# Embedding gathers, bilinear field-pair interactions and a three-layer scoring tower

A Trainium2 kernel in raw Bass, and a series of changes to it. Each change is traced through the code, then its result is given.

Pool gathers the embedding rows of 32 fields. ACT doubles each field into rows_twice, PE transposes it into tr_ps, ACT keeps it in e_pair, and from field 1 on ACT and the DVE split it into e_hi and e_lo. PE then walks 136 units of one or two pair blocks, multiplying kernel tiles from the k_split ring with e_hi and e_lo into three t_ps slots. The DVE, or Pool through t_copy on some later units, multiplies each result with e_pair into seven prod slots, and PE sums the products through a selector matmul into z_ps, which ACT copies out per chunk for the dense tower. Counting semaphores order every engine: each names an event (t_done, prod_done, summed, e_lo_done, doubled and so on), and a wait gives the count at which a slot is full or free.

## The inputs

The reference program's inputs, by name, type and shape:

~~~text
dense_ctx: float32 [512, 16]
ids: int32 [512, 32]
tbl_0: float32 [1250, 64]
tbl_1: float32 [12500, 64]
tbl_2: float32 [1250, 64]
tbl_3: float32 [1250, 64]
tbl_4: float32 [1000, 64]
tbl_5: float32 [1250, 64]
tbl_6: float32 [12500, 64]
tbl_7: float32 [1000, 64]
tbl_8: float32 [1000, 64]
tbl_9: float32 [12500, 64]
tbl_10: float32 [12500, 64]
tbl_11: float32 [125000, 64]
tbl_12: float32 [125000, 64]
tbl_13: float32 [125000, 64]
tbl_14: float32 [12500, 64]
tbl_15: float32 [1250, 64]
tbl_16: float32 [1000, 64]
tbl_17: float32 [1250, 64]
tbl_18: float32 [1250, 64]
tbl_19: float32 [1250, 64]
tbl_20: float32 [12500, 64]
tbl_21: float32 [12500, 64]
tbl_22: float32 [1250, 64]
tbl_23: float32 [1250, 64]
tbl_24: float32 [1250, 64]
tbl_25: float32 [1000, 64]
tbl_26: float32 [1250, 64]
tbl_27: float32 [1250, 64]
tbl_28: float32 [1250, 64]
tbl_29: float32 [1000, 64]
tbl_30: float32 [1250, 64]
tbl_31: float32 [1000, 64]
W_top1: float32 [512, 512]
b_top1: float32 [512]
W_top2: float32 [512, 256]
b_top2: float32 [256]
W_top3: float32 [256, 1]
L0_rec_kernel: float32 [64, 496, 64]
~~~

## The kernel

This version passes the check below.

~~~python
from contextlib import ExitStack
import numpy as np
import concourse.bass as bass
from concourse import mybir
from concourse.alu_op_type import AluOpType as ALU
F32, F32R, I32 = mybir.dt.float32, mybir.dt.float32r, mybir.dt.int32
ACT = mybir.ActivationFunctionType
P = 128
BATCH, FIELDS, EMBED = 512, 32, 64
DENSE, HID1, HID2 = 16, 512, 256
NB = BATCH // P
GROUPS = FIELDS // 2
PSUM_BANKS, BANK = 8, 512
BLOCKS = [(j, pair) for j in range(1, FIELDS) for pair in range((j + 1) // 2)]
NBLOCKS = len(BLOCKS)
UNIT = 2
UNITS = [(j, pair, min(UNIT, (j + 1) // 2 - pair)) for j in range(1, FIELDS)
         for pair in range(0, (j + 1) // 2, UNIT)]
NUNITS = len(UNITS)
FIRST_BLOCK = [sum(u[2] for u in UNITS[:k]) for k in range(NUNITS + 1)]
UNITS_THROUGH = [sum(u[0] <= j for u in UNITS) for j in range(FIELDS)]
CHUNK = 64
CHUNKS = NBLOCKS // CHUNK
STRIPS = 4
SEL_W = 62
K_GROUP = 16
K_GROUPS = NBLOCKS // K_GROUP
K_STAGES = 3
K_RING = 8
ROW_RING = 16
M_RING = 3
T_RING = 3
COPY_RING = 2
P_RING = 7
LAG = 3
LO_LAG = 1
EARLY = 5
def unit_of_block(t):
    return next(k for k in range(NUNITS) if FIRST_BLOCK[k + 1] > t)
OPERANDS_AFTER, LO_AFTER = {-1: [0, 1]}, {-1: [0, 1]}
for _f in range(2, FIELDS):
    _last = UNITS_THROUGH[_f - 1] - 1
    _first = UNITS_THROUGH[_f - 2]
    OPERANDS_AFTER.setdefault(_last if _f <= EARLY else _first, []).append(_f)
    LO_AFTER.setdefault(_last if _f <= EARLY else min(_first + LO_LAG, _last), []).append(_f)
SPLIT_AFTER = {-1: [0, 1]}
for _g in range(2, K_GROUPS):
    _at = UNITS_THROUGH[_g - 1] - 1 if _g < K_RING else unit_of_block(K_GROUP * (_g - K_RING + 1) + 8)
    SPLIT_AFTER.setdefault(_at, []).append(_g)
GATHERED = 22
def on_pool(k):
    return UNITS[k][0] >= GATHERED and k % 4 == 3
def pool_units(k):
    return sum(on_pool(i) for i in range(k + 1))
def dve_units(k):
    return k + 1 - pool_units(k)
def tower(nc, ids, tables, kernel_t, consts, w1, dense_t, b1, w2, b2, w3, y):
    ctx = ExitStack()
    with ctx:
        def sb(name, shape, dt=F32):
            return ctx.enter_context(nc.sbuf_tensor(name, shape, dt))
        def ps(name, shape):
            return ctx.enter_context(nc.psum_tensor(name, shape, F32))
        def sem(name):
            return ctx.enter_context(nc.semaphore(name))
        idx = sb("idx", [P, FIELDS * NB], I32)
        rows = sb("rows", [P, ROW_RING, NB, EMBED])
        const = sb("const", [P, P + SEL_W])
        identity, selector = const[:, 0:P], const[:, P:P + SEL_W]
        rows_twice = sb("rows_twice", [P, 2, NB, 2, EMBED])
        e_pair = sb("e_pair", [P, GROUPS, BATCH])
        e_hi = sb("e_hi", [P, M_RING, BATCH], F32R)
        e_lo = sb("e_lo", [P, M_RING, BATCH], F32R)
        k_stage = sb("k_stage", [P, K_STAGES, K_GROUP // 2, P])
        k_split = sb("k_split", [P, K_RING * K_GROUP // 2, 2, P], F32R)
        t_copy = sb("t_copy", [P, COPY_RING, UNIT * BATCH])
        prod = sb("prod", [P, P_RING, UNIT * BATCH])
        z_sb = sb("z_sb", [P, CHUNKS, BATCH])
        dense_sb = sb("dense_sb", [P, BATCH])
        w1_sb = sb("w1_sb", [P, CHUNKS + 1, HID1])
        w2_sb = sb("w2_sb", [P, HID1 // P, HID2])
        w3_sb = sb("w3_sb", [P, HID2 // P])
        b1_sb = sb("b1_sb", [P, HID1 // P])
        b2_sb = sb("b2_sb", [P, HID2 // P])
        h1_sb = rows[:, 0:8].rearrange("p (m f) t e -> p m (f t e)", m=4)
        h2_sb = rows[:, 8:12].rearrange("p (m f) t e -> p m (f t e)", m=2)
        y_sb = rows[0:1, 12:14].rearrange("p f t e -> p (f t e)")
        t_ps = ps("t_ps", [P, T_RING * UNIT, BANK])
        tr_ps = ps("tr_ps", [P, NB, P])
        z_ps = ps("z_ps", [P, BANK])
        ids_arrived = sem("ids_arrived")
        const_arrived = sem("const_arrived")
        weights_arrived = sem("weights_arrived")
        rows_arrived = [sem(f"rows_arrived_{f}") for f in range(FIELDS)]
        k_arrived = [sem(f"k_arrived_{s}") for s in range(K_STAGES)]
        k_hi_done = sem("k_hi_done")
        k_lo_done = sem("k_lo_done")
        doubled = sem("doubled")
        transposed = sem("transposed")
        e_hi_done = sem("e_hi_done")
        e_pair_done = sem("e_pair_done")
        e_lo_done = sem("e_lo_done")
        t_done = sem("t_done")
        t_copied = sem("t_copied")
        prod_done = sem("prod_done")
        pool_prod_done = sem("pool_prod_done")
        summed = sem("summed")
        z_done = sem("z_done")
        h1_ready, h1_act = sem("h1_ready"), sem("h1_act")
        h2_ready, h2_act = sem("h2_ready"), sem("h2_act")
        y_ready, y_done, y_stored = sem("y_ready"), sem("y_done"), sem("y_stored")
        block = ctx.enter_context(nc.Block())
        def halves(g):
            ring = (g % K_RING) * (K_GROUP // 2)
            at = slice(ring, ring + K_GROUP // 2)
            return g % K_STAGES, at, ((slice(0, 64), slice(64, 128), 0), (slice(64, 128), slice(0, 64), 1))
        def wait_for_sum(engine, k):
            if k >= P_RING:
                engine.wait_ge(summed, -(-FIRST_BLOCK[k - P_RING + 1] // STRIPS))
        def freed_units(g):
            return unit_of_block(K_GROUP * (g - K_RING + 1) - 1) + 1
        @block.sync
        def _(sp):
            sp.dma_start(idx[:], ids).then_inc(ids_arrived, 16)
            sp.dma_start(const[:], consts).then_inc(const_arrived, 16)
            for g in range(K_GROUPS):
                if g >= K_STAGES:
                    sp.wait_ge(k_lo_done, 2 * (g - K_STAGES + 1))
                n = K_GROUP // 2
                sp.dma_start(k_stage[:, g % K_STAGES], kernel_t[:, g * n:(g + 1) * n, :]).then_inc(
                    k_arrived[g % K_STAGES], 16)
                if g == K_STAGES:
                    for dst, src in ((w1_sb, w1), (w2_sb, w2), (w3_sb, w3), (b1_sb, b1), (b2_sb, b2),
                                     (dense_sb, dense_t)):
                        sp.dma_start(dst[:], src).then_inc(weights_arrived, 16)
            sp.wait_ge(y_done, 1)
            sp.dma_start(y, y_sb).then_inc(y_stored, 16)
            sp.wait_ge(y_stored, 16)
        @block.gpsimd
        def _(pool):
            pool.wait_ge(ids_arrived, 16)
            for f in range(FIELDS):
                if f >= ROW_RING:
                    pool.wait_ge(doubled, f - ROW_RING + 1)
                for t in range(NB):
                    at = f * NB + t
                    nc.gpsimd.indirect_dma_start(
                        out=rows[:, f % ROW_RING, t, :], out_offset=None, in_=tables[f],
                        in_offset=bass.IndirectOffsetOnAxis(ap=idx[:, at:at + 1], axis=0),
                    ).then_inc(rows_arrived[f], 16)
            for f in range(FIELDS):
                pool.wait_ge(rows_arrived[f], 16 * NB)
            for k in range(NUNITS):
                if on_pool(k):
                    j, pair, n = UNITS[k]
                    pool.wait_ge(t_copied, pool_units(k))
                    wait_for_sum(pool, k)
                    nc.gpsimd.tensor_tensor(
                        prod[:, k % P_RING, 0:n * BATCH], t_copy[:, pool_units(k) % COPY_RING, 0:n * BATCH],
                        e_pair[:, pair:pair + n, :].rearrange("p n b -> p (n b)"), ALU.mult).then_inc(
                            pool_prod_done, 1)
        @block.scalar
        def _(act):
            def double(f):
                act.wait_ge(rows_arrived[f], 16 * NB)
                if f >= 2:
                    act.wait_ge(transposed, f - 1)
                nc.scalar.copy(rows_twice[:, f % 2],
                               rows[:, f % ROW_RING].unsqueeze(2).broadcast_to([P, NB, 2, EMBED])).then_inc(doubled, 1)
            def operands(f):
                act.wait_ge(transposed, f + 1)
                half = slice(64 * (f % 2), 64 * (f % 2) + 64)
                nc.scalar.copy(e_pair[half, f // 2, :], tr_ps[half].rearrange("p t b -> p (t b)")).then_inc(
                    e_pair_done, 1)
                if f >= 1:
                    if f > M_RING:
                        act.wait_ge(t_done, UNITS_THROUGH[f - M_RING])
                    nc.scalar.copy(e_hi[:, f % M_RING, :], tr_ps[:].rearrange("p t b -> p (t b)")).then_inc(
                        e_hi_done, 1)
                if f + 1 < FIELDS:
                    double(f + 1)
            def split(g):
                stage, at, parts = halves(g)
                act.wait_ge(k_arrived[stage], 16 * (g // K_STAGES + 1))
                if g >= K_RING:
                    act.wait_ge(t_done, freed_units(g))
                for here, _, col in parts:
                    nc.scalar.copy(k_split[here, at, col, :], k_stage[here, stage]).then_inc(k_hi_done, 1)
            double(0)
            for k in range(-1, NUNITS):
                if k >= 0 and on_pool(k):
                    n = UNITS[k][2]
                    bank = UNIT * (k % T_RING)
                    act.wait_ge(t_done, k + 1)
                    if pool_units(k) > COPY_RING:
                        act.wait_ge(pool_prod_done, pool_units(k) - COPY_RING)
                    nc.scalar.copy(t_copy[:, pool_units(k) % COPY_RING, 0:n * BATCH],
                                   t_ps[:, bank:bank + n, :].rearrange("p n b -> p (n b)")).then_inc(t_copied, 1)
                for g in SPLIT_AFTER.get(k, ()):
                    split(g)
                for f in OPERANDS_AFTER.get(k, ()):
                    operands(f)
                done = FIRST_BLOCK[max(k - LAG, 0)] // CHUNK
                before = FIRST_BLOCK[max(k - 1 - LAG, 0)] // CHUNK
                for c in range(before, done):
                    act.wait_ge(summed, (c + 1) * CHUNK // STRIPS)
                    nc.scalar.copy(z_sb[:, c, :], z_ps[:]).then_inc(z_done, 1)
            act.wait_ge(summed, NBLOCKS // STRIPS)
            nc.scalar.copy(z_sb[:, CHUNKS - 1, :], z_ps[:]).then_inc(z_done, 1)
            act.wait_ge(weights_arrived, 16 * 6)
            for m in range(0, HID1 // P, 2):
                act.wait_ge(h1_ready, m + 1)
                nc.scalar.activation(h1_sb[:, m, :], t_ps[:, m, :], ACT.Relu, bias=b1_sb[:, m:m + 1]).then_inc(
                    h1_act, 1)
            act.wait_ge(h2_ready, 1)
            nc.scalar.activation(h2_sb[:, 0, :], t_ps[:, 4, :], ACT.Relu, bias=b2_sb[:, 0:1]).then_inc(h2_act, 1)
            act.wait_ge(y_ready, 1)
            nc.scalar.copy(y_sb, z_ps[0:1, :]).then_inc(y_done, 1)
        @block.vector
        def _(dve):
            def operands(f):
                if f >= 1:
                    dve.wait_ge(e_hi_done, f)
                    nc.vector.tensor_tensor(
                        e_lo[:, f % M_RING, :], tr_ps[:].rearrange("p t b -> p (t b)"),
                        e_hi[:, f % M_RING, :].bitcast(F32), ALU.subtract).then_inc(e_lo_done, 1)
            def split(g):
                stage, at, parts = halves(g)
                for n, (here, there, col) in enumerate(parts):
                    dve.wait_ge(k_hi_done, 2 * g + n + 1)
                    nc.vector.tensor_tensor(k_split[there, at, col, :], k_stage[here, stage],
                                            k_split[here, at, col, :].bitcast(F32),
                                            ALU.subtract).then_inc(k_lo_done, 1)
            for k in range(-1, NUNITS):
                if k >= 0 and not on_pool(k):
                    j, pair, n = UNITS[k]
                    if pair + n == (j + 1) // 2 or pair == 0:
                        dve.wait_ge(e_pair_done, min(2 * (pair + n), j + 1))
                    wait_for_sum(dve, k)
                    dve.wait_ge(t_done, k + 1)
                    bank = UNIT * (k % T_RING)
                    nc.vector.tensor_tensor(
                        prod[:, k % P_RING, 0:n * BATCH], t_ps[:, bank:bank + n, :].rearrange("p n b -> p (n b)"),
                        e_pair[:, pair:pair + n, :].rearrange("p n b -> p (n b)"), ALU.mult).then_inc(prod_done, 1)
                for f in LO_AFTER.get(k, ()):
                    operands(f)
                for g in SPLIT_AFTER.get(k, ()):
                    split(g)
            dve.wait_ge(weights_arrived, 16 * 6)
            for m in range(1, HID1 // P, 2):
                dve.wait_ge(h1_ready, m + 1)
                nc.vector.tensor_scalar(h1_sb[:, m, :], t_ps[:, m, :], b1_sb[:, m:m + 1], 0.0, ALU.add,
                                        ALU.max).then_inc(h1_act, 1)
            dve.wait_ge(h2_ready, 2)
            nc.vector.tensor_scalar(h2_sb[:, 1, :], t_ps[:, 5, :], b2_sb[:, 1:2], 0.0, ALU.add,
                                    ALU.max).then_inc(h2_act, 1)
        @block.tensor
        def _(pe):
            def transpose(f):
                if f >= 1:
                    pe.wait_ge(e_pair_done, f)
                if f >= 2:
                    pe.wait_ge(e_lo_done, f - 1)
                pe.wait_ge(doubled, f + 1)
                for t in range(NB):
                    last = nc.tensor.transpose(tr_ps[:, t, :], rows_twice[:, f % 2, t].rearrange("p h e -> p (h e)"),
                                               identity)
                last.then_inc(transposed, 1)
            def sum_up(first):
                chunk, within = divmod(first, CHUNK)
                if chunk and not within:
                    pe.wait_ge(z_done, chunk)
                last_unit = unit_of_block(first + STRIPS - 1)
                pe.wait_ge(prod_done, dve_units(last_unit))
                if pool_units(last_unit):
                    pe.wait_ge(pool_prod_done, pool_units(last_unit))
                r = within // STRIPS
                for s in range(STRIPS):
                    k = unit_of_block(first + s)
                    col = (first + s - FIRST_BLOCK[k]) * BATCH
                    last = nc.tensor.matmul(
                        z_ps[32 * s:32 * s + 32, :], selector[:, SEL_W - 32 - 2 * r:SEL_W - 2 * r],
                        prod[:, k % P_RING, col:col + BATCH], start=(within == 0),
                        stop=(within == CHUNK - STRIPS))
                last.then_inc(summed, 1)
            pe.wait_ge(const_arrived, 16)
            sums = 0
            for k in range(-1, NUNITS):
                if k >= 0:
                    j, pair, n = UNITS[k]
                    if pair == 0:
                        pe.wait_ge(e_lo_done, j)
                    if k >= T_RING:
                        if on_pool(k - T_RING):
                            pe.wait_ge(t_copied, pool_units(k - T_RING))
                        else:
                            pe.wait_ge(prod_done, dve_units(k - T_RING))
                    for i in range(n):
                        t = FIRST_BLOCK[k] + i
                        if t % K_GROUP == 0:
                            pe.wait_ge(k_lo_done, 2 * (t // K_GROUP + 1))
                        tile = k_split[:, t // 2 % (K_RING * K_GROUP // 2), t % 2, :]
                        bank = t_ps[:, UNIT * (k % T_RING) + i, :]
                        nc.tensor.matmul(bank, tile, e_hi[:, j % M_RING, :], start=True, stop=False)
                        last = nc.tensor.matmul(bank, tile, e_lo[:, j % M_RING, :], start=False, stop=True)
                    last.then_inc(t_done, 1)
                for f in OPERANDS_AFTER.get(k, ()):
                    transpose(f)
                while sums + STRIPS <= FIRST_BLOCK[max(k - LAG + 1, 0)]:
                    sum_up(sums)
                    sums += STRIPS
            while sums < NBLOCKS:
                sum_up(sums)
                sums += STRIPS
            pe.wait_ge(weights_arrived, 16 * 6)
            pe.wait_ge(z_done, CHUNKS)
            for m in range(HID1 // P):
                cols = slice(m * P, (m + 1) * P)
                nc.tensor.matmul(t_ps[:, m, :], w1_sb[:, CHUNKS, cols], dense_sb[:], start=True, stop=False)
                for c in range(CHUNKS):
                    last = nc.tensor.matmul(t_ps[:, m, :], w1_sb[:, c, cols], z_sb[:, c, :], start=False,
                                            stop=(c == CHUNKS - 1))
                last.then_inc(h1_ready, 1)
            pe.wait_ge(h1_act, HID1 // P)
            for m in range(HID2 // P):
                for c in range(HID1 // P):
                    last = nc.tensor.matmul(t_ps[:, 4 + m, :], w2_sb[:, c, m * P:(m + 1) * P], h1_sb[:, c, :],
                                            start=(c == 0), stop=(c == HID1 // P - 1))
                last.then_inc(h2_ready, 1)
            pe.wait_ge(h2_act, HID2 // P)
            for c in range(HID2 // P):
                last = nc.tensor.matmul(z_ps[0:1, :], w3_sb[:, c:c + 1], h2_sb[:, c, :], start=(c == 0),
                                        stop=(c == HID2 // P - 1))
            last.then_inc(y_ready, 1)
def kernel(**inputs):
    import concourse.bacc as bacc
    from concourse.bass_utils import run_bass_kernel_spmd
    pair_index = {}
    for i in range(FIELDS):
        for j in range(i + 1, FIELDS):
            pair_index[i, j] = len(pair_index)
    ids = np.asarray(inputs["ids"]).reshape(NB, P, FIELDS).transpose(1, 2, 0).reshape(P, FIELDS * NB)
    k_in = np.asarray(inputs["L0_rec_kernel"])
    w1_in = np.asarray(inputs["W_top1"])
    k_t = np.zeros((P, NBLOCKS // 2, 2, EMBED), k_in.dtype)
    w1 = np.zeros((CHUNKS + 1, P, HID1), w1_in.dtype)
    for t, (j, pair) in enumerate(BLOCKS):
        for h in range(2):
            i = 2 * pair + h
            if i < j:
                n = pair_index[i, j]
                k_t[64 * (t % 2):64 * (t % 2) + 64, t // 2, h, :] = k_in[:, n, :]
                within = t % CHUNK
                w1[t // CHUNK, 32 * (within % STRIPS) + 2 * (within // STRIPS) + h] = w1_in[n]
    w1[CHUNKS, 0:DENSE] = w1_in[len(pair_index):]
    dense_in = np.asarray(inputs["dense_ctx"])
    dense_t = np.zeros((P, BATCH), dense_in.dtype)
    dense_t[0:DENSE] = dense_in.T
    consts = np.zeros((P, P + SEL_W), np.float32)
    consts[:, 0:P] = np.eye(P)
    consts[0:64, P + 30] = 1.0
    consts[64:128, P + 31] = 1.0
    arrays = {
        "ids": ids,
        **{f"table_{f}": np.asarray(inputs[f"tbl_{f}"]) for f in range(FIELDS)},
        "kernel_t": k_t.reshape(P, NBLOCKS // 2, 2 * EMBED),
        "consts": consts,
        "w1": w1.transpose(1, 0, 2),
        "dense_t": dense_t,
        "b1": np.asarray(inputs["b_top1"]).reshape(HID1 // P, P).T,
        "w2": np.asarray(inputs["W_top2"]).reshape(HID1 // P, P, HID2).transpose(1, 0, 2),
        "b2": np.asarray(inputs["b_top2"]).reshape(HID2 // P, P).T,
        "w3": np.asarray(inputs["W_top3"]).reshape(HID2 // P, P).T,
    }
    arrays = {n: np.ascontiguousarray(a) for n, a in arrays.items()}
    nc = bacc.Bacc("TRN2", target_bir_lowering=False, num_devices=1)
    ap = {n: nc.dram_tensor(n, a.shape, mybir.dt.from_np(a.dtype), kind="ExternalInput").ap()
          for n, a in arrays.items()}
    y = nc.dram_tensor("y", (1, BATCH), F32, kind="ExternalOutput").ap()
    tower(nc, ap["ids"], [ap[f"table_{f}"] for f in range(FIELDS)], ap["kernel_t"], ap["consts"], ap["w1"],
          ap["dense_t"], ap["b1"], ap["w2"], ap["b2"], ap["w3"], y)
    result = run_bass_kernel_spmd(nc, [arrays], core_ids=[0])
    return np.asarray(result.results[0]["y"]).reshape(BATCH, 1)
~~~

## The check

Each version is built for the chip and then run in the instruction-level simulator with its race detector on. The run must end, and the outputs must be finite and agree with the reference within bounds. A version can fail by a data race (a PSUM bank conflict among them), a semaphore race, a deadlock, NaN or inf, wrong values, a read of memory that it has not written, or a refusal by the build. The simulator fills memory that was never written with NaN and refuses most reads of bytes that still belong to an earlier tile.

## Change 1, to the kernel above

~~~diff
--- before.py
+++ after.py
@@ -33,21 +33,20 @@
 COPY_RING = 2
 P_RING = 7
 LAG = 3
-LO_LAG = 1
-EARLY = 5
+EARLY = 10
 def unit_of_block(t):
     return next(k for k in range(NUNITS) if FIRST_BLOCK[k + 1] > t)
 OPERANDS_AFTER, LO_AFTER = {-1: [0, 1]}, {-1: [0, 1]}
 for _f in range(2, FIELDS):
     _last = UNITS_THROUGH[_f - 1] - 1
-    _first = UNITS_THROUGH[_f - 2]
-    OPERANDS_AFTER.setdefault(_last if _f <= EARLY else _first, []).append(_f)
-    LO_AFTER.setdefault(_last if _f <= EARLY else min(_first + LO_LAG, _last), []).append(_f)
+    _middle = (UNITS_THROUGH[_f - 2] + _last) // 2
+    OPERANDS_AFTER.setdefault(_last if _f <= EARLY else _middle, []).append(_f)
+    LO_AFTER.setdefault(_last if _f <= EARLY else min(_middle + 2, _last), []).append(_f)
 SPLIT_AFTER = {-1: [0, 1]}
 for _g in range(2, K_GROUPS):
     _at = UNITS_THROUGH[_g - 1] - 1 if _g < K_RING else unit_of_block(K_GROUP * (_g - K_RING + 1) + 8)
     SPLIT_AFTER.setdefault(_at, []).append(_g)
-GATHERED = 22
+GATHERED = 24
 def on_pool(k):
     return UNITS[k][0] >= GATHERED and k % 4 == 3
 def pool_units(k):
@@ -236,13 +235,14 @@
                     j, pair, n = UNITS[k]
                     if pair + n == (j + 1) // 2 or pair == 0:
                         dve.wait_ge(e_pair_done, min(2 * (pair + n), j + 1))
-                    wait_for_sum(dve, k)
+                    if k >= P_RING:
+                        dve.wait_ge(summed, -(-FIRST_BLOCK[k - P_RING + 1] // STRIPS))
                     dve.wait_ge(t_done, k + 1)
                     bank = UNIT * (k % T_RING)
                     nc.vector.tensor_tensor(
                         prod[:, k % P_RING, 0:n * BATCH], t_ps[:, bank:bank + n, :].rearrange("p n b -> p (n b)"),
                         e_pair[:, pair:pair + n, :].rearrange("p n b -> p (n b)"), ALU.mult).then_inc(prod_done, 1)
-                for f in LO_AFTER.get(k, ()):
+                for f in OPERANDS_AFTER.get(k, ()):
                     operands(f)
                 for g in SPLIT_AFTER.get(k, ()):
                     split(g)
~~~

The change moves later operand preparation to the middle of the previous field's units, raises EARLY to 10 and GATHERED to 24, and issues the DVE's e_lo subtraction from OPERANDS_AFTER. Two things are to be checked: whether the DVE's wait on e_hi_done can always be met without work queued behind it, and whether e_hi and e_lo slots are rewritten only after their last matmul.

For f > 10, `_middle` lies among field f - 1's units: f = 11 gives (15 + 17) // 2 = 16, f = 31 gives (120 + 127) // 2 = 123. At that unit, or at `_last` for f from 2 to 10, PE runs `transpose(f)` behind its matmuls, needing doubled f + 1, e_pair_done f and e_lo_done f - 1, all queued at earlier units. On ACT, `split(g)` stands ahead of the e_hi copy and needs t_done of older units and, through SP, only the DVE's split g - 3, also earlier. A t_copy at a Pool unit needs its own t_done and Pool's product two Pool units back. So e_hi_done f needs nothing behind the DVE's wait.

e_hi and e_lo have three slots, chosen by `f % M_RING`. ACT waits for `UNITS_THROUGH[f - M_RING]` on t_done before it writes e_hi; f = 31 waits for 112, every unit through field 28, which held that slot. t_done rides on a unit's last matmul, and the Trainium skill's TensorE page states that matmuls complete in program order. The DVE writes e_lo only after e_hi_done f, so the same wait frees both slots.

Verdict: it passes the check.

Result: the version passed the check.

## Change 2, on top of change 1

~~~diff
--- before.py
+++ after.py
@@ -33,6 +33,7 @@
 COPY_RING = 2
 P_RING = 7
 LAG = 3
+POOL_SPLITS = 13
 EARLY = 10
 def unit_of_block(t):
     return next(k for k in range(NUNITS) if FIRST_BLOCK[k + 1] > t)
@@ -235,14 +236,13 @@
                     j, pair, n = UNITS[k]
                     if pair + n == (j + 1) // 2 or pair == 0:
                         dve.wait_ge(e_pair_done, min(2 * (pair + n), j + 1))
-                    if k >= P_RING:
-                        dve.wait_ge(summed, -(-FIRST_BLOCK[k - P_RING + 1] // STRIPS))
+                    wait_for_sum(dve, k)
                     dve.wait_ge(t_done, k + 1)
                     bank = UNIT * (k % T_RING)
                     nc.vector.tensor_tensor(
                         prod[:, k % P_RING, 0:n * BATCH], t_ps[:, bank:bank + n, :].rearrange("p n b -> p (n b)"),
                         e_pair[:, pair:pair + n, :].rearrange("p n b -> p (n b)"), ALU.mult).then_inc(prod_done, 1)
-                for f in OPERANDS_AFTER.get(k, ()):
+                for f in LO_AFTER.get(k, ()):
                     operands(f)
                 for g in SPLIT_AFTER.get(k, ()):
                     split(g)
~~~

The change issues the DVE's e_lo subtraction from LO_AFTER instead of OPERANDS_AFTER, calls wait_for_sum in place of its inlined body, and defines POOL_SPLITS. Two things are to be checked: whether each e_lo subtraction is queued before any DVE wait that depends on its e_lo_done, and whether tr_ps keeps field f until that subtraction has read it.

The DVE's `operands(f)` stands at `_last` for f <= 10 and at `min(_middle + 2, _last)` above: unit 17 for f = 11, unit 125 for f = 31, where field 30 ends at unit 127. On PE, e_lo_done f is awaited at field f's first unit, index `_last + 1`, and in `transpose(f + 1)`, placed among field f's units. Every DVE product through `_last` needs t_done of a unit ahead of both, and `wait_for_sum(dve, k)` needs sums from PE iterations earlier than k. ACT's e_hi copy stands at `_middle` or `_last`, never later than the subtraction. The DVE's waits on k_hi_done ahead of the subtraction need ACT copies that stand ahead of ACT's `operands(f + 1)`. So each subtraction is queued before any DVE wait that needs it.

tr_ps holds one field. Its next writer, `transpose(f + 1)`, waits for e_pair_done f + 1 and e_lo_done f. The DVE signals e_lo_done once per field from field 1 on, so count f means that field f's subtraction has finished. That subtraction itself waited for e_hi_done f. All three readers of field f are therefore done before tr_ps is overwritten. No line reads POOL_SPLITS.

Verdict: it passes the check.

Result: the version passed the check.

## Change 3, to the kernel above

~~~diff
--- before.py
+++ after.py
@@ -28,21 +28,24 @@
 K_STAGES = 3
 K_RING = 8
 ROW_RING = 16
-M_RING = 3
+M_RING = 4
 T_RING = 3
 COPY_RING = 2
 P_RING = 7
 LAG = 3
 LO_LAG = 1
+LEAD = 3
 EARLY = 5
 def unit_of_block(t):
     return next(k for k in range(NUNITS) if FIRST_BLOCK[k + 1] > t)
 OPERANDS_AFTER, LO_AFTER = {-1: [0, 1]}, {-1: [0, 1]}
+_lo_at = -1
 for _f in range(2, FIELDS):
     _last = UNITS_THROUGH[_f - 1] - 1
-    _first = UNITS_THROUGH[_f - 2]
-    OPERANDS_AFTER.setdefault(_last if _f <= EARLY else _first, []).append(_f)
-    LO_AFTER.setdefault(_last if _f <= EARLY else min(_first + LO_LAG, _last), []).append(_f)
+    _at = _last if _f <= EARLY else max(_last - LEAD, _lo_at)
+    OPERANDS_AFTER.setdefault(_at, []).append(_f)
+    _lo_at = min(_at + LO_LAG, _last)
+    LO_AFTER.setdefault(_lo_at, []).append(_f)
 SPLIT_AFTER = {-1: [0, 1]}
 for _g in range(2, K_GROUPS):
     _at = UNITS_THROUGH[_g - 1] - 1 if _g < K_RING else unit_of_block(K_GROUP * (_g - K_RING + 1) + 8)
@@ -177,8 +180,6 @@
                         act.wait_ge(t_done, UNITS_THROUGH[f - M_RING])
                     nc.scalar.copy(e_hi[:, f % M_RING, :], tr_ps[:].rearrange("p t b -> p (t b)")).then_inc(
                         e_hi_done, 1)
-                if f + 1 < FIELDS:
-                    double(f + 1)
             def split(g):
                 stage, at, parts = halves(g)
                 act.wait_ge(k_arrived[stage], 16 * (g // K_STAGES + 1))
@@ -196,10 +197,15 @@
                         act.wait_ge(pool_prod_done, pool_units(k) - COPY_RING)
                     nc.scalar.copy(t_copy[:, pool_units(k) % COPY_RING, 0:n * BATCH],
                                    t_ps[:, bank:bank + n, :].rearrange("p n b -> p (n b)")).then_inc(t_copied, 1)
+                fields = OPERANDS_AFTER.get(k, [])
+                for f in fields:
+                    operands(f)
+                    if f != fields[-1]:
+                        double(f + 1)
                 for g in SPLIT_AFTER.get(k, ()):
                     split(g)
-                for f in OPERANDS_AFTER.get(k, ()):
-                    operands(f)
+                if fields and fields[-1] + 1 < FIELDS:
+                    double(fields[-1] + 1)
                 done = FIRST_BLOCK[max(k - LAG, 0)] // CHUNK
                 before = FIRST_BLOCK[max(k - 1 - LAG, 0)] // CHUNK
                 for c in range(before, done):
~~~

The change deepens M_RING to 4, schedules operands up to LEAD units before a field's last unit, and moves ACT's operands ahead of the splits, with most double calls left behind them. Two things are to be checked: whether PE, ACT and DVE can all proceed where one unit carries two fields or a transpose awaits that unit's e_lo_done, and whether every double(f) runs once, before operands(f).

Unit 3 carries two fields: f = 5 has `_at` = 3, and f = 6 has max(5 - 3, 3) = 3. PE's `transpose(6)` waits for e_lo_done 5. The DVE issues that subtraction after product 3, whose matmuls PE has already queued, and needs e_hi_done 5, which ACT signals in `operands(5)`, ahead of `operands(6)`. ACT's `split(5)` comes after `operands(6)`; the DVE's matching split stands behind e_lo for field 5, so it holds nothing back.

At unit 4 `transpose(7)` waits for e_lo_done 6, issued after product 4, and unit 4's matmuls precede that transpose. From f = 8 on, `_at` lies past the previous `_lo_at`: 6 against 5, 124 against 117. The four-slot wait, t_done `UNITS_THROUGH[f - M_RING]`, names older units still; f = 6 needs 2.

`double(0)` runs up front. The list [0, 1] gives `double(1)` between its operands and `double(2)` after the splits. Unit 3 gives `double(6)` between and `double(7)` after. Every one-field list before that of f = 31 gives `double(f + 1)`, and f = 31 gives none. Each field is doubled once, before its `operands(f)`.

Verdict: it passes the check.

Result: the version passed the check.

## Change 4, to the kernel above

~~~diff
--- before.py
+++ after.py
@@ -47,7 +47,7 @@
 for _g in range(2, K_GROUPS):
     _at = UNITS_THROUGH[_g - 1] - 1 if _g < K_RING else unit_of_block(K_GROUP * (_g - K_RING + 1) + 8)
     SPLIT_AFTER.setdefault(_at, []).append(_g)
-GATHERED = 22
+GATHERED = 20
 def on_pool(k):
     return UNITS[k][0] >= GATHERED and k % 4 == 3
 def pool_units(k):
@@ -236,13 +236,14 @@
                     j, pair, n = UNITS[k]
                     if pair + n == (j + 1) // 2 or pair == 0:
                         dve.wait_ge(e_pair_done, min(2 * (pair + n), j + 1))
-                    wait_for_sum(dve, k)
+                    if k >= P_RING:
+                        dve.wait_ge(summed, -(-FIRST_BLOCK[k - P_RING + 1] // STRIPS))
                     dve.wait_ge(t_done, k + 1)
                     bank = UNIT * (k % T_RING)
                     nc.vector.tensor_tensor(
                         prod[:, k % P_RING, 0:n * BATCH], t_ps[:, bank:bank + n, :].rearrange("p n b -> p (n b)"),
                         e_pair[:, pair:pair + n, :].rearrange("p n b -> p (n b)"), ALU.mult).then_inc(prod_done, 1)
-                for f in LO_AFTER.get(k, ()):
+                for f in OPERANDS_AFTER.get(k, ()):
                     operands(f)
                 for g in SPLIT_AFTER.get(k, ()):
                     split(g)
~~~

The change lowers GATHERED to 20, so Pool multiplies units from earlier fields, inlines the DVE's wait_for_sum, and issues the DVE's e_lo subtraction from OPERANDS_AFTER. Two things are to be checked: whether the DVE's earlier wait on e_hi_done depends on nothing queued behind it, and whether t_copied orders Pool's added units after the t_copy and e_pair writes they read.

The DVE now waits for e_hi_done f after the first unit of field f - 1 once f > 5; f = 21 stands at unit 55. On ACT `operands(21)` there needs transposed 22 and t_done `UNITS_THROUGH[18]` = 50. PE's `transpose(21)` follows unit 55's matmuls and needs doubled 22, e_pair_done 21 and e_lo_done 20, all from field 20's operands at unit 50. Where ACT has a `split(g)` ahead of its operands, it needs the DVE's split g - 3, queued at an earlier unit. Nothing behind the DVE's wait is needed.

GATHERED at 20 adds units 55, 59 and 63 to Pool, numbered 1, 2 and 3 by `pool_units`. ACT signals t_copied once per copy in that order, Pool waits for the same number, and both use slot `pool_units(k) % COPY_RING`. The third copy first waits for pool_prod_done 1. The highest e_pair field these units read is 19, in unit 59. PE awaited e_pair_done 20 in `transpose(20)` at unit 50, before unit 55's matmuls; t_done then leads to ACT's copy and t_copied to Pool. Both inputs are written before Pool reads.

Verdict: it passes the check.

Result: the version passed the check.

## Change 5, on top of change 3

~~~diff
--- before.py
+++ after.py
@@ -188,6 +188,7 @@
                 for here, _, col in parts:
                     nc.scalar.copy(k_split[here, at, col, :], k_stage[here, stage]).then_inc(k_hi_done, 1)
             double(0)
+            double(1)
             for k in range(-1, NUNITS):
                 if k >= 0 and on_pool(k):
                     n = UNITS[k][2]
~~~

The change adds a double(1) call on ACT directly after double(0), ahead of the unit loop. Two things are to be checked: whether a doubled count of f + 1 means that rows_twice holds field f when transpose(f) reads it, and whether no write to rows_twice[:, 1] can overlap the transpose of field 1.

ACT queues `double(0)` and `double(1)`, bringing doubled to 1 and 2. At k = -1 `fields` is [0, 1], so after `operands(0)` the line `if f != fields[-1]:` calls `double(1)` again and doubled reaches 3. `double(2)` then makes it 4. From field 2 on, a count of f + 1 no longer means that field f is in rows_twice: `transpose(2)` waits for doubled 3, which the repeat supplies.

Both `double(1)` calls write rows_twice[:, 1]. `double` waits on transposed only for f >= 2, and its wait on `rows_arrived[f]` speaks of the gather alone. The one other wait between the two writes is transposed 1 in `operands(0)`. PE's `transpose(0)` reached that count after waiting for doubled 1, so it vouches for `double(0)` and not for the first `double(1)`.

The second write to rows_twice[:, 1] is thus unordered against the first, a data race. It comes before the miscount can act, because `transpose(2)` stands only behind unit 0. The repeat is also unordered against `transpose(1)`, whose doubled 2 the first call already met.

Verdict: it fails with a data race.

Result: the version failed with a data race.

~~~text
RaceCondition: Single-core race (core 0)
WRITE(rows_twice) without proper synchronization with prior op WRITE(rows_twice) which is Activation instruction #2, but this WRITE is only synchronized with Activation instructions through #1.
Prior Instruction I-586 : ACT TensorCopy wait:S[rows_arrived_1]>=64 out=[dt.float32@rows_twice_set+512:[[1024, 128], [1, 512]]] in=[dt.float32@rows_set+256:[[4096, 128], [64, 4], [0, 2], [1, 64]]]  update:S[doubled]++1
Current Instruction I-590 : ACT TensorCopy wait:S[rows_arrived_1]>=64 out=[dt.float32@rows_twice_set+512:[[1024, 128], [1, 512]]] in=[dt.float32@rows_set+256:[[4096, 128], [64, 4], [0, 2], [1, 64]]]  update:S[doubled]++1
~~~
